# Graph attention with residual and layer norm, fast path plus general fallback

A Trainium2 kernel in raw Bass, and a series of changes to it. Each change is traced through the code, then its result is given.

With B = 8, N = 1024 and D = 128 the work is G = 64 row tiles of 128 rows, taken in QUADS = 16 groups of four; x travels in 32 pairs of tiles. Sync loads x and adjacency and stores results, and gpsimd splits scaled x into two fp16 parts, turns adjacency into an additive mask and normalises. The tensor engine transposes, forms edge scores in PSUM with the mask added, and multiplies probabilities by x; scalar applies the slope and the exponential, and vector merges, adds the residual and gathers statistics. Every engine runs a prologue, steady loops over quads and a tail, ordered against one another by counting semaphores such as `x_split`, `hT_ready`, `edges_ready` and `out_ready`. At the end a fault count over the seen ranges decides whether the slower general path recomputes everything.

## The reference

~~~python
import numpy as np
import jax
import jax.numpy as jnp
def _softmax(x, axis=-1):
    return jax.nn.softmax(x, axis=axis)
def _gelu(x):
    return jax.nn.gelu(x, approximate=True)
def _silu(x):
    return jax.nn.silu(x)
def _sigmoid(x):
    return jax.nn.sigmoid(x)
def _layernorm(x, axis=-1, eps=1e-05):
    m = jnp.mean(x, axis=axis, keepdims=True)
    v = jnp.var(x, axis=axis, keepdims=True)
    return (x - m) / jnp.sqrt(v + eps)
def _scatter_add(tgt, idx, src, axis=0):
    return tgt.at[idx].add(src)
def _segment_sum(src, seg, n):
    return jax.ops.segment_sum(src, seg, n)
kernel_name = 'mk_adj_resnorm_d1_adj_r2_959adb'
def setup_inputs(seed: int=0):
    np.random.seed(seed)
    _w = jnp.asarray
    def _rec_inputs():
        import jax
        import jax.numpy as jnp
        _gk = jax.random.key(seed)
        x = -0.0002928 + 1 * jax.random.normal(jax.random.fold_in(_gk, 1), (8, 1024, 128), jnp.float32)
        _a = jax.random.bernoulli(jax.random.fold_in(_gk, 2), 0.015625, (8, 1024, 1024))
        adj = _a.astype(jnp.int32)
        return (x, adj)
    x, adj = _rec_inputs()
    def _L0_gnn_setup():
        import jax, jax.numpy as jnp
        import numpy as np
        LEAKY_SLOPE = 0.2
        NEG_INF = -9000000000000000.0
        def _edge_scores(h, a_k):
            e = jnp.einsum('bid,bjd->bij', h * a_k[:, 0], h)
            return jax.nn.leaky_relu(e, negative_slope=LEAKY_SLOPE)
        key = jax.random.key(seed)
        k1, k2, k3, k4, k5, k6 = jax.random.split(key, 6)
        B, N, D = (32, 256, 128)
        hidden = jax.random.normal(k1, (B, N, D), dtype=jnp.float32)
        adj = jax.random.randint(k2, (B, N, N), 0, 5, dtype=jnp.int32)
        a_0 = jax.random.normal(k3, (D, 1), dtype=jnp.float32)
        a_1 = jax.random.normal(k4, (D, 1), dtype=jnp.float32)
        a_2 = jax.random.normal(k5, (D, 1), dtype=jnp.float32)
        a_3 = jax.random.normal(k6, (D, 1), dtype=jnp.float32)
        return {'hidden': hidden, 'adj': adj, 'a_0': a_0, 'a_1': a_1, 'a_2': a_2, 'a_3': a_3}
    _L0_gnn_all = _L0_gnn_setup()
    _L0_gnn_in = {k: v for k, v in _L0_gnn_all.items() if k in ('a_0', 'a_1', 'a_2', 'a_3')}
    del _L0_gnn_all
    return {'x': x, 'adj': adj, 'L0_gnn_a_0': _L0_gnn_in['a_0'], 'L0_gnn_a_1': _L0_gnn_in['a_1'], 'L0_gnn_a_2': _L0_gnn_in['a_2'], 'L0_gnn_a_3': _L0_gnn_in['a_3']}
def reference(x, adj, L0_gnn_a_0, L0_gnn_a_1, L0_gnn_a_2, L0_gnn_a_3):
    import jax
    import jax.numpy as jnp
    def _L0_gnn_ref(hidden, adj, a_0, a_1, a_2, a_3):
        import jax, jax.numpy as jnp
        import numpy as np
        LEAKY_SLOPE = 0.2
        NEG_INF = -9000000000000000.0
        def _edge_scores(h, a_k):
            e = jnp.einsum('bid,bjd->bij', h * a_k[:, 0], h)
            return jax.nn.leaky_relu(e, negative_slope=LEAKY_SLOPE)
        h = hidden
        e_0 = _edge_scores(h, a_0)
        e_1 = _edge_scores(h, a_1)
        e_2 = _edge_scores(h, a_2)
        e_3 = _edge_scores(h, a_3)
        scores = jnp.where(adj == 1, e_0, NEG_INF)
        scores = jnp.where(adj == 2, e_1, scores)
        scores = jnp.where(adj == 3, e_2, scores)
        scores = jnp.where(adj == 4, e_3, scores)
        alpha = jax.nn.softmax(scores, axis=-1)
        return jnp.einsum('bij,bjd->bid', alpha, h)
    x = _layernorm(x + _L0_gnn_ref(x, adj, L0_gnn_a_0, L0_gnn_a_1, L0_gnn_a_2, L0_gnn_a_3), axis=-1)
    return x
_drawn_inputs = setup_inputs
def setup_inputs(seed=0):
    import zlib
    import numpy as np
    out = dict(_drawn_inputs(seed))
    spreads = {}
    factors = {}
    for name, (base, spread) in spreads.items():
        noise = np.random.default_rng([zlib.crc32(name.encode()), seed]).standard_normal(out[name].shape)
        drawn = base * np.exp(spread * noise) if base else spread * noise
        out[name] = jnp.asarray(drawn.astype(out[name].dtype))
    for name, factor in factors.items():
        out[name] = (out[name] * factor).astype(out[name].dtype)
    return out
~~~

## The kernel

This version passes the check below.

~~~python
import concourse.bass as bass
from concourse import mybir
from contextlib import ExitStack
F32 = mybir.dt.float32
F16 = mybir.dt.float16
BF16 = mybir.dt.bfloat16
I32 = mybir.dt.int32
ALU = mybir.AluOpType
ACT = mybir.ActivationFunctionType
AX_X = mybir.AxisListType.X
P = 128
SLOPE = 0.2
NEG_INF = -9000000000000000.0
EPS = 1e-05
BANK = 512
KINDS = 4
X_SCALE = 2.0 ** 9
AX_SCALE = 2.0 ** 6
X_LIMIT = 64.0
A_LIMIT = 8.0
E_SCALE = X_SCALE * AX_SCALE
NO_EDGE = 2.0 ** 70
MAX_LIMIT = 1e15
VAR_LIMIT = 1e30
P_LOG_SCALE = 6.931471805599453
def gnn_layer(nc, x, adj, a_all, out):
    B, N, D = x.shape
    T = N // P
    xd = x.rearrange("b (t p) d -> b p t d", p=P)
    adjd = adj.rearrange("b (t p) j -> b t p j", p=P)
    outd = out.rearrange("b (t p) d -> b t p d", p=P)
    ctx = ExitStack()
    with ctx:
        def sb(name, shape, dt=F32):
            return ctx.enter_context(nc.sbuf_tensor(name, shape, dt))
        def ps(name, shape, dt=F32):
            return ctx.enter_context(nc.psum_tensor(name, shape, dt))
        def sem(name):
            return ctx.enter_context(nc.semaphore(name))
        ident = sb("ident", [P, P])
        a_cols = sb("a_cols", [P, KINDS])
        g_x = sb("g_x", [P, T, D])
        g_hT = sb("g_hT", [P, N])
        g_ahT = sb("g_ahT", [P, KINDS, P])
        g_adj = sb("g_adj", [P, N], I32)
        g_is_kind = sb("g_is_kind", [P, KINDS, N], I32)
        g_sloped = sb("g_sloped", [P, N])
        g_leaky = sb("g_leaky", [P, N])
        g_scores = sb("g_scores", [P, N])
        g_probs = sb("g_probs", [P, N])
        g_probsT = sb("g_probsT", [P, T, P])
        g_small = sb("g_small", [P, 16])
        g_stats = sb("g_stats", [P, 6])
        g_y = sb("g_y", [P, D])
        g_o = sb("g_o", [P, D])
        ident_zeroed = sem("ident_zeroed")
        ident_ready = sem("ident_ready")
        a_loaded = sem("a_loaded")
        g_x_loaded = sem("g_x_loaded")
        g_adj_loaded = sem("g_adj_loaded")
        g_xT_ready = sem("g_xT_ready")
        g_hT_ready = sem("g_hT_ready")
        g_ahT_ready = sem("g_ahT_ready")
        g_dve_done = sem("g_dve_done")
        g_edges_ready = sem("g_edges_ready")
        g_sloped_ready = sem("g_sloped_ready")
        g_leaky_ready = sem("g_leaky_ready")
        g_selected = sem("g_selected")
        g_negmax_ready = sem("g_negmax_ready")
        g_probs_ready = sem("g_probs_ready")
        g_probsT_ready = sem("g_probsT_ready")
        g_probsT_copied = sem("g_probsT_copied")
        g_out_ready = sem("g_out_ready")
        g_var_ready = sem("g_var_ready")
        g_std_ready = sem("g_std_ready")
        g_o_ready = sem("g_o_ready")
        g_stored = sem("g_stored")
        g_negmax = g_small[:, 0:1]
        g_sum = g_small[:, 1:2]
        g_rsum = g_small[:, 2:3]
        g_meanvar = g_small[:, 3:5]
        g_vareps = g_small[:, 5:6]
        g_std = g_small[:, 6:7]
        g_rstd = g_small[:, 7:8]
        G = B * T
        QUADS = G // 4
        x_raw = sb("x_raw", [P, 2, 2, D])
        xs = sb("xs", [P, 32, D])
        x_pair = sb("x_pair", [P, 32, 2, D], F16)
        ax = sb("ax", [P, 2, D])
        ax_pair = sb("ax_pair", [P, 8, 2, D], F16)
        a_row = sb("a_row", [P, D])
        x_factor = sb("x_factor", [P, 2, D])
        a_scaled = sb("a_scaled", [P, 2, D])
        hT = sb("hT", [P, 4, 16, P], F16)
        adj_in = sb("adj_in", [P, 4, N], I32)
        mask = sb("mask", [P, 4, N], BF16)
        sloped = sb("sloped", [P, 2, N])
        leaky = sb("leaky", [P, 2, N])
        row_max = sb("row_max", [P, 4])
        exp_bias = sb("exp_bias", [P, 4])
        probs = sb("probs", [P, 2, N])
        prob_sum = sb("prob_sum", [P, 4])
        sum_inv = sb("sum_inv", [P, 4])
        pT_hi = sb("pT_hi", [P, 2, N], F16)
        pT_lo = sb("pT_lo", [P, 2, N], F16)
        y = sb("y", [P, 4, D])
        stats = sb("stats", [P, 4, 6])
        ln = sb("ln", [P, 2, 10, 2])
        power = sb("power", [P, 2])
        y_out = sb("y_out", [P, 2, 2, D])
        ident_bf = sb("ident_bf", [P, P], BF16)
        ident_f16 = sb("ident_f16", [P, P], F16)
        ones = sb("ones", [P, 1])
        seen_max = sb("seen_max", [P, 4])
        seen_min = sb("seen_min", [P, 4])
        seen_x = sb("seen_x", [P, 1])
        seen_a = sb("seen_a", [P, 1])
        seen_var = sb("seen_var", [P, 2])
        chunk_x = sb("chunk_x", [P, 1])
        faults = sb("faults", [P, 16])
        fault_count = sb("fault_count", [P, 1])
        fault_flag = sb("fault_flag", [1, 1], I32)
        ps_edge = ps("ps_edge", [P, 2, N])
        ps_trans = ps("ps_trans", [P, T, P])
        ps_out = ps("ps_out", [P, BANK])
        ps_prep = ps("ps_prep", [P, 4, 2, P], F16)
        ps_edges = ps_edge[:, 0, :]
        consts_ready = sem("consts_ready")
        a_row_loaded = sem("a_row_loaded")
        x_loaded = [sem(f"x_loaded{k}") for k in range(2)]
        adj_loaded = [sem(f"adj_loaded{k}") for k in range(4)]
        ax_ready = sem("ax_ready")
        x_split = sem("x_split")
        prepT_ready = sem("prepT_ready")
        hT_ready = sem("hT_ready")
        mask_ready = sem("mask_ready")
        edges_ready = sem("edges_ready")
        sloped_ready = sem("sloped_ready")
        leaky_ready = sem("leaky_ready")
        bias_ready = sem("bias_ready")
        probs_ready = sem("probs_ready")
        pT_ready = sem("pT_ready")
        hi_ready = sem("hi_ready")
        lo_ready = sem("lo_ready")
        pv_ready = sem("pv_ready")
        inv_ready = sem("inv_ready")
        y_ready = sem("y_ready")
        stats_ready = sem("stats_ready")
        x_checked = sem("x_checked")
        x_joined = sem("x_joined")
        ln_step = sem("ln_step")
        out_ready = sem("out_ready")
        out_stored = [sem(f"out_stored{k}") for k in range(2)]
        pool_chain = sem("pool_chain")
        dve_chain = sem("dve_chain")
        faults_ready = sem("faults_ready")
        faults_summed = sem("faults_summed")
        flag_ready = sem("flag_ready")
        block = ctx.enter_context(nc.Block())
        xq = x.rearrange("b (q s p) d -> (b q) p s d", p=P, s=2)
        outq = out.rearrange("b (q s p) d -> (b q) p s d", p=P, s=2)
        adjg = adj.rearrange("b (t p) j -> (b t) p j", p=P)
        def at(ap, k):
            return ap[bass.ds(k, 1)].rearrange("a ... -> (a ...)") if False else ap[bass.ds(k, 1)]
        def general_sync(sp):
            sp.sem_inc(g_stored, 16)
            with sp.Fori(0, B) as b:
                sp.wait_ge(g_o_ready, b * T + 1)
                sp.dma_start(g_x[:, :, :], xd[bass.ds(b, 1)].rearrange("a p t d -> (a p) t d")).then_inc(g_x_loaded, 16)
                with sp.Fori(0, T) as t:
                    sp.wait_ge(g_ahT_ready, b * T + t + 1)
                    sp.dma_start(g_adj[:, :], adjd[bass.ds(b, 1), bass.ds(t, 1)].rearrange("a c p j -> (a c p) j")).then_inc(g_adj_loaded, 16)
                    sp.wait_ge(g_o_ready, b * T + t + 2)
                    sp.dma_start(outd[bass.ds(b, 1), bass.ds(t, 1)].rearrange("a c p d -> (a c p) d"), g_o[:, :]).then_inc(g_stored, 16)
            sp.wait_ge(g_stored, 16 * B * T + 16)
        def general_tensor(pe):
            pe.sem_inc(g_probsT_ready, 1)
            with pe.Fori(0, B) as b:
                pe.wait_ge(g_x_loaded, b * 16 + 16)
                pe.wait_ge(g_probsT_copied, b * T + 1)
                for t in range(T):
                    last = pe.transpose(ps_trans[:, t, :], g_x[:, t, :], ident[:, :])
                last.then_inc(g_xT_ready, 1)
                pe.wait_ge(g_hT_ready, b + 1)
                pe.nop(nofuse=True)
                with pe.Fori(0, T) as t:
                    pe.wait_ge(g_ahT_ready, b * T + t + 2)
                    for k in range(KINDS):
                        pe.wait_ge(g_leaky_ready, (b * T + t) * KINDS + k + 1)
                        for c in range(0, N, BANK):
                            last = pe.matmul(ps_edges[:, c:c + BANK], g_ahT[:, k, :], g_hT[:, c:c + BANK],
                                             start=True, stop=True)
                        last.then_inc(g_edges_ready, 1)
                    pe.wait_ge(g_probs_ready, b * T + t + 1)
                    for j in range(T):
                        last = pe.transpose(ps_trans[:, j, :], g_probs[:, j * P:(j + 1) * P], ident[:, :])
                    last.then_inc(g_probsT_ready, 1)
                    pe.wait_ge(g_probsT_copied, b * T + t + 2)
                    for j in range(T):
                        last = pe.matmul(ps_out[:, 0:D], g_probsT[:, j, :], g_x[:, j, :],
                                         start=(j == 0), stop=(j == T - 1))
                    last.then_inc(g_out_ready, 1)
        def general_scalar(act):
            with act.Fori(0, B * T) as g:
                for k in range(KINDS):
                    act.wait_ge(g_edges_ready, g * KINDS + k + 1)
                    act.wait_ge(g_leaky_ready, g * KINDS + k + 1)
                    act.activation(g_sloped[:, :], ps_edges[:, :], ACT.Copy, scale=SLOPE).then_inc(g_sloped_ready, 1)
                act.wait_ge(g_negmax_ready, g + 1)
                act.wait_ge(g_probsT_ready, g + 1)
                act.activation(g_probs[:, :], g_scores[:, :], ACT.Exp, bias=g_negmax,
                               accum_out=g_sum).then_inc(g_probs_ready, 1)
                act.wait_ge(g_var_ready, g + 1)
                act.activation(g_std, g_vareps, ACT.Sqrt).then_inc(g_std_ready, 1)
        def general_vector(dve):
            for credited in (g_o_ready, g_ahT_ready, g_leaky_ready, g_probsT_copied):
                dve.sem_inc(credited, 1)
            with dve.Fori(0, B) as b:
                dve.wait_ge(g_xT_ready, b + 1)
                dve.tensor_copy(g_hT[:, :], ps_trans[:, :, :].rearrange("p t d -> p (t d)")).then_inc(g_hT_ready, 1)
                dve.wait_ge(g_hT_ready, b + 1)
                dve.nop(nofuse=True)
                with dve.Fori(0, T) as t:
                    g = b * T + t
                    STEPS = 5
                    dve.wait_ge(g_adj_loaded, g * 16 + 16)
                    dve.memset(g_scores[:, :], NEG_INF)
                    for k in range(KINDS):
                        dve.tensor_scalar(g_ahT[:, k, :], g_hT[:, bass.ds(t * P, P)], a_cols[:, k:k + 1], None, ALU.mult)
                        last = dve.tensor_scalar(g_is_kind[:, k, :], g_adj[:, :], float(k + 1), None, ALU.is_equal)
                    last.then_inc(g_ahT_ready, 1)
                    dve.wait_ge(g_ahT_ready, g + 2)
                    for k in range(KINDS):
                        dve.wait_ge(g_sloped_ready, g * KINDS + k + 1)
                        dve.tensor_tensor(g_leaky[:, :], ps_edges[:, :], g_sloped[:, :], ALU.max).then_inc(g_leaky_ready, 1)
                        dve.wait_ge(g_leaky_ready, g * KINDS + k + 2)
                        dve.nop(nofuse=True)
                        dve.copy_predicated(g_scores[:, :], g_is_kind[:, k, :], g_leaky[:, :]).then_inc(g_selected, 1)
                        dve.wait_ge(g_selected, g * KINDS + k + 1)
                    dve.tensor_reduce(g_negmax, g_scores[:, :], axis=AX_X, op=ALU.max, negate=True).then_inc(g_negmax_ready, 1)
                    dve.wait_ge(g_probsT_ready, g + 2)
                    dve.tensor_copy(g_probsT[:, :, :], ps_trans[:, :, :]).then_inc(g_probsT_copied, 1)
                    dve.reciprocal(g_rsum, g_sum).then_inc(g_dve_done, 1)
                    dve.wait_ge(g_out_ready, g + 1)
                    dve.wait_ge(g_dve_done, g * STEPS + 1)
                    dve.scalar_tensor_tensor(g_y[:, :], ps_out[:, 0:D], g_rsum,
                                             g_x[:, bass.ds(t, 1), :].rearrange("p a d -> p (a d)"),
                                             op0=ALU.mult, op1=ALU.add).then_inc(g_dve_done, 1)
                    dve.wait_ge(g_dve_done, g * STEPS + 2)
                    dve.bn_stats(g_stats[:, :], g_y[:, :]).then_inc(g_dve_done, 1)
                    dve.wait_ge(g_dve_done, g * STEPS + 3)
                    dve.nop(nofuse=True)
                    dve.bn_aggr(g_meanvar, g_stats[:, :]).then_inc(g_dve_done, 1)
                    dve.wait_ge(g_dve_done, g * STEPS + 4)
                    dve.tensor_scalar(g_vareps, g_meanvar[:, 1:2], EPS, None, ALU.add).then_inc(g_var_ready, 1)
                    dve.wait_ge(g_std_ready, g + 1)
                    dve.reciprocal(g_rstd, g_std).then_inc(g_dve_done, 1)
                    dve.wait_ge(g_dve_done, g * STEPS + 5)
                    dve.wait_ge(g_stored, g * 16 + 16)
                    dve.tensor_scalar(g_o[:, :], g_y[:, :], g_meanvar[:, 0:1], g_rstd,
                                      ALU.subtract, ALU.mult).then_inc(g_o_ready, 1)
        def load_adj(eng, g, s, first=False):
            if not first:
                eng.wait_ge(mask_ready, g - 3)
            eng.dma_start(adj_in[:, s, :], adjg[bass.ds(g, 1)].rearrange("a p j -> (a p) j")).then_inc(adj_loaded[s], 16)
        def load_x(eng, q, k, first=False):
            if not first:
                eng.wait_ge(x_split, q - 1)
                eng.wait_ge(x_checked, q - 1)
            eng.dma_start(x_raw[:, k, :, :], xq[bass.ds(q, 1)].rearrange("a p s d -> (a p) s d")).then_inc(x_loaded[k], 16)
        def store_out(eng, q, k):
            eng.wait_ge(out_ready, q + 1)
            eng.dma_start(outq[bass.ds(q, 1)].rearrange("a p s d -> (a p) s d"), y_out[:, k, :, :]).then_inc(out_stored[k], 16)
        def split_pair(pool, q, i, k, first=False):
            slot = (i % 8) * 4 + 2 * k
            ax_slot = (i % 2) * 4 + 2 * k
            n = 6 * q
            xs_q = xs[:, bass.ds(slot, 2), :]
            pool.wait_ge(x_loaded[k], 16 * i + 16)
            pool.tensor_tensor(xs_q, x_raw[:, k, :, :], x_factor[:, :, :], ALU.mult).then_inc(pool_chain, 1)
            pool.wait_ge(pool_chain, n + 1)
            pool.nop(nofuse=True)
            pool.tensor_copy(x_pair[:, bass.ds(slot, 2), 0, :], xs_q).then_inc(pool_chain, 1)
            pool.tensor_tensor(ax[:, :, :], xs_q, a_scaled[:, :, :], ALU.mult).then_inc(pool_chain, 1)
            pool.wait_ge(pool_chain, n + 2)
            pool.tensor_tensor(x_pair[:, bass.ds(slot, 2), 1, :], xs_q, x_pair[:, bass.ds(slot, 2), 0, :], ALU.subtract).then_inc(pool_chain, 1)
            if not first:
                pool.wait_ge(prepT_ready, q - 3)
            pool.wait_ge(pool_chain, n + 3)
            pool.nop(nofuse=True)
            pool.tensor_copy(ax_pair[:, bass.ds(ax_slot, 2), 0, :], ax[:, :, :]).then_inc(pool_chain, 1)
            pool.wait_ge(pool_chain, n + 5)
            pool.tensor_tensor(ax_pair[:, bass.ds(ax_slot, 2), 1, :], ax[:, :, :],
                               ax_pair[:, bass.ds(ax_slot, 2), 0, :], ALU.subtract).then_inc(x_split, 1)
            pool.sem_inc(pool_chain, 1)
        def make_mask(pool, g, i, s, first=False):
            pool.wait_ge(adj_loaded[s], 16 * i + 16)
            if not first:
                pool.wait_ge(edges_ready, g - 3)
            pool.nop(nofuse=True)
            pool.tensor_scalar(mask[:, s, :], adj_in[:, s, :], -1.0, NO_EDGE, ALU.add, ALU.mult).then_inc(mask_ready, 1)
        def prepare_transposes(pe, q, i, k, first=False):
            pe.wait_ge(x_split, q + 1)
            if not first:
                pe.wait_ge(hT_ready, q)
            slot = (i % 8) * 4 + 2 * k
            ax_slot = (i % 2) * 4 + 2 * k
            for s in range(2):
                for m in range(2):
                    pe.transpose(ps_prep[:, m, s, :], x_pair[:, bass.ds(slot + s, 1), m, :].rearrange("p a d -> p (a d)"), ident_f16[:, :])
                    last = pe.transpose(ps_prep[:, 2 + m, s, :], ax_pair[:, bass.ds(ax_slot + s, 1), m, :].rearrange("p a d -> p (a d)"), ident_f16[:, :])
            last.then_inc(prepT_ready, 1)
        def prepare_copy(dve, q, i, k):
            dve.wait_ge(prepT_ready, q + 1)
            slot = (i % 4) * 4 + 2 * k
            dve.tensor_copy(hT[:, :, bass.ds(slot, 2), :], ps_prep[:, :, :, :]).then_inc(hT_ready, 1)
        def edges(pe, g, i, s, b, first=False):
            z = ps_edge[:, s % 2, :]
            tile = (i % 4) * 4 + s
            batch = (b % 2) * T
            pe.wait_ge(hT_ready, b * (T // 2) + T // 2)
            if not first:
                pe.wait_ge(leaky_ready, g - 1)
            for kind, moving in ((2, (0, 1)), (3, (0,))):
                w = hT[:, kind, bass.ds(tile, 1), :].rearrange("p a d -> p (a d)")
                for m in moving:
                    for c in range(N // BANK):
                        pe.matmul(z[:, c * BANK:(c + 1) * BANK], w,
                                  hT[:, m, bass.ds(batch + c * (BANK // P), BANK // P), :].rearrange("p t d -> p (t d)"),
                                  start=(kind == 2 and m == 0), stop=False)
            pe.wait_ge(mask_ready, g + 1)
            for c in range(N // BANK):
                last = pe.matmul(z[:, c * BANK:(c + 1) * BANK], ident_bf[:, :], mask[:, s, c * BANK:(c + 1) * BANK],
                                 start=False, stop=True)
            last.then_inc(edges_ready, 1)
        def slope(act, g, s):
            act.wait_ge(edges_ready, g + 1)
            act.activation(sloped[:, s % 2, :], ps_edge[:, s % 2, :], ACT.Relu, scale=(1.0 - SLOPE) / SLOPE).then_inc(sloped_ready, 1)
        def merge(dve, g, s, first=False):
            dve.wait_ge(sloped_ready, g + 1)
            if not first:
                dve.wait_ge(probs_ready, g - 1)
            dve.nop(nofuse=True)
            dve.tensor_tensor_reduce(out=leaky[:, s % 2, :], in0=ps_edge[:, s % 2, :], in1=sloped[:, s % 2, :],
                                     scale=1.0 / E_SCALE, scalar=-3.0e38, op0=ALU.add, op1=ALU.max,
                                     accum_out=row_max[:, s:s + 1]).then_inc(leaky_ready, 1)
            dve.wait_ge(leaky_ready, g + 1)
            dve.tensor_scalar(exp_bias[:, s:s + 1], row_max[:, s:s + 1], -1.0, P_LOG_SCALE, ALU.mult, ALU.add).then_inc(bias_ready, 1)
        def exponentials(act, g, s, first=False):
            act.wait_ge(bias_ready, g + 1)
            if not first:
                act.wait_ge(pT_ready, g - 1)
            act.activation(probs[:, s % 2, :], leaky[:, s % 2, :], ACT.Exp, bias=exp_bias[:, s:s + 1],
                           accum_out=prob_sum[:, s:s + 1]).then_inc(probs_ready, 1)
        def transposes(pe, g, s, first=False):
            pe.wait_ge(probs_ready, g + 1)
            if not first:
                pe.wait_ge(lo_ready, g)
            for j in range(T):
                last = pe.transpose(ps_trans[:, j, :], probs[:, s % 2, j * P:(j + 1) * P], ident[:, :])
            last.then_inc(pT_ready, 1)
        def split_high(act, g, s, first=False):
            act.wait_ge(pT_ready, g + 1)
            if not first:
                act.wait_ge(pv_ready, g - 1)
            act.activation(pT_hi[:, s % 2, :], ps_trans[:, :, :].rearrange("p t d -> p (t d)"), ACT.Copy).then_inc(hi_ready, 1)
        def split_rest(dve, g, s):
            dve.wait_ge(hi_ready, g + 1)
            dve.tensor_tensor(pT_lo[:, s % 2, :], ps_trans[:, :, :].rearrange("p t d -> p (t d)"), pT_hi[:, s % 2, :],
                              ALU.subtract).then_inc(lo_ready, 1)
        def gather(pe, g, s, b, first=False):
            pe.wait_ge(lo_ready, g + 1)
            if not first:
                pe.wait_ge(y_ready, g)
            batch = (b % 4) * T
            for j in range(T):
                xj = [x_pair[:, bass.ds(batch + j, 1), m, :].rearrange("p a d -> p (a d)") for m in range(2)]
                pj = slice(j * P, (j + 1) * P)
                pe.matmul(ps_out[:, 0:D], pT_hi[:, s % 2, pj], xj[0], start=(j == 0), stop=False)
                pe.matmul(ps_out[:, 0:D], pT_hi[:, s % 2, pj], xj[1], start=False, stop=False)
                last = pe.matmul(ps_out[:, 0:D], pT_lo[:, s % 2, pj], xj[0], start=False, stop=(j == T - 1))
            last.then_inc(pv_ready, 1)
        def residual(dve, g, i, s, first=False):
            dve.wait_ge(probs_ready, g + 1)
            dve.reciprocal(sum_inv[:, s:s + 1], prob_sum[:, s:s + 1]).then_inc(inv_ready, 1)
            dve.wait_ge(pv_ready, g + 1)
            if not first:
                dve.wait_ge(out_ready, 2 * i - 1 + s // 2)
            dve.wait_ge(inv_ready, g + 1)
            dve.scalar_tensor_tensor(y[:, s, :], ps_out[:, 0:D], sum_inv[:, s:s + 1],
                                     xs[:, bass.ds((i % 8) * 4 + s, 1), :].rearrange("p a d -> p (a d)"),
                                     op0=ALU.mult, op1=ALU.add).then_inc(y_ready, 1)
            dve.wait_ge(y_ready, g + 1)
            dve.bn_stats(stats[:, s, :], y[:, s, :]).then_inc(stats_ready, 1)
        def check_maxima(dve, i):
            dve.wait_ge(leaky_ready, 4 * i + 4)
            dve.tensor_tensor(seen_max[:, :], seen_max[:, :], row_max[:, :], ALU.max).then_inc(dve_chain, 1)
            dve.tensor_tensor(seen_min[:, :], seen_min[:, :], row_max[:, :], ALU.min).then_inc(dve_chain, 1)
            dve.wait_ge(dve_chain, 2 * i + 2)
        def check_x(dve, q, i, k, first=False):
            if not first:
                dve.wait_ge(x_joined, q)
            dve.wait_ge(x_loaded[k], 16 * i + 16)
            dve.tensor_reduce(chunk_x[:, :], x_raw[:, k, :, :].rearrange("p s d -> p (s d)"), axis=AX_X, op=ALU.max,
                              apply_absolute_value=True).then_inc(x_checked, 1)
            dve.wait_ge(x_checked, q + 1)
            dve.tensor_tensor(seen_x[:, :], seen_x[:, :], chunk_x[:, :], ALU.max).then_inc(x_joined, 1)
        def normalise(pool, q, i, k, first=False):
            st = [stats[:, 2 * k:2 * k + 2, c] for c in range(6)]
            v = [ln[:, k, c, :] for c in range(10)]
            n = 6 * q
            pool.wait_ge(stats_ready, 2 * q + 2)
            pool.tensor_tensor(v[0], st[1], st[4], ALU.add)
            pool.tensor_tensor(v[1], st[1], st[4], ALU.subtract)
            pool.tensor_tensor(v[2], st[2], st[5], ALU.add).then_inc(ln_step, 1)
            pool.wait_ge(ln_step, n + 1)
            pool.tensor_tensor(v[3], v[1], v[1], ALU.mult)
            pool.tensor_scalar(v[4], v[2], 4.0 / D, 4.0 * EPS * X_SCALE * X_SCALE, ALU.mult, ALU.add).then_inc(ln_step, 1)
            pool.wait_ge(ln_step, n + 2)
            pool.tensor_tensor(v[5], v[3], v[4], ALU.add).then_inc(ln_step, 1)
            pool.wait_ge(ln_step, n + 3)
            pool.tensor_tensor(v[6], v[5], power[:, :], ALU.pow).then_inc(ln_step, 1)
            pool.tensor_tensor(seen_var[:, :], seen_var[:, :], v[5], ALU.add)
            pool.wait_ge(ln_step, n + 4)
            pool.nop(nofuse=True)
            pool.tensor_scalar(v[7], v[6], 2.0, 1.0, ALU.mult, ALU.mult)
            pool.tensor_tensor(v[8], v[0], v[6], ALU.mult).then_inc(ln_step, 1)
            pool.wait_ge(ln_step, n + 5)
            pool.nop(nofuse=True)
            pool.tensor_scalar(v[9], v[8], -1.0, 1.0, ALU.mult, ALU.mult).then_inc(ln_step, 1)
            pool.wait_ge(ln_step, n + 6)
            if not first:
                pool.wait_ge(out_stored[k], 16 * i)
            pool.nop(nofuse=True)
            for s in range(2):
                last = pool.tensor_scalar(y_out[:, k, s, :], y[:, 2 * k + s, :], v[7][:, s:s + 1], v[9][:, s:s + 1],
                                          ALU.mult, ALU.add)
            last.then_inc(out_ready, 1)
        PREP = 5
        def needs_general(eng):
            eng.wait_ge(flag_ready, 1)
            return eng.value_load(fault_flag[0:1, 0:1]) != 0
        @block.sync
        def _(sp):
            sp.dma_start(a_row[:, :], a_all[0].rearrange("d a -> a d").broadcast_to([P, D])).then_inc(a_row_loaded, 16)
            for q in range(2):
                load_x(sp, q, q, first=True)
            for g in range(4):
                load_adj(sp, g, g, first=True)
            for k in range(KINDS):
                sp.dma_start(a_cols[:, k:k + 1], a_all[k]).then_inc(a_loaded, 16)
            for q in range(2, 8):
                load_x(sp, q, q % 2)
            def step(i, with_x, with_out):
                for k in range(2):
                    for s in (2 * k, 2 * k + 1):
                        load_adj(sp, 4 * i + 4 + s, s)
                    if with_out:
                        store_out(sp, 2 * i - 4 + k, k)
                    if with_x:
                        load_x(sp, 2 * i + 8 + k, k)
            step(0, True, False)
            step(1, True, False)
            with sp.Fori(2, QUADS - 4) as i:
                step(i, True, True)
            with sp.Fori(QUADS - 4, QUADS - 1) as i:
                step(i, False, True)
            for i in range(QUADS - 3, QUADS):
                for k in range(2):
                    store_out(sp, 2 * i + k, k)
            for k in range(2):
                sp.wait_ge(out_stored[k], 16 * QUADS)
            with sp.If(needs_general(sp)):
                general_sync(sp)
        @block.gpsimd
        def _(pool):
            pool.memset(ident[:, :], 0.0).then_inc(ident_zeroed, 1)
            pool.memset(power[:, :], -0.5)
            pool.memset(ones[:, :], 1.0)
            pool.memset(x_factor[:, :, :], X_SCALE)
            pool.memset(seen_var[:, :], 0.0)
            pool.memset(seen_max[:, :], 0.0)
            pool.memset(seen_min[:, :], 0.0)
            pool.memset(seen_x[:, :], 0.0)
            pool.wait_ge(ident_zeroed, 1)
            pool.affine_select(out=ident[:, :], in_=ident[:, :], compare_op=ALU.not_equal, fill=1.0, base=0,
                               pattern=[[-1, P]], channel_multiplier=1).then_inc(ident_ready, 1)
            pool.wait_ge(ident_ready, 1)
            pool.tensor_copy(ident_bf[:, :], ident[:, :])
            pool.tensor_copy(ident_f16[:, :], ident[:, :])
            pool.wait_ge(a_row_loaded, 16)
            for s in range(2):
                last = pool.tensor_scalar(a_scaled[:, s, :], a_row[:, :], SLOPE * AX_SCALE / X_SCALE, 1.0, ALU.mult, ALU.mult)
            last.then_inc(consts_ready, 1)
            pool.wait_ge(consts_ready, 1)
            for q in range(4):
                split_pair(pool, q, q // 2, q % 2, first=True)
            for g in range(4):
                make_mask(pool, g, 0, g, first=True)
            for q in range(4, 8):
                split_pair(pool, q, q // 2, q % 2)
            def step(i, with_split, with_norm, first=False):
                for k in range(2):
                    for s in (2 * k, 2 * k + 1):
                        make_mask(pool, 4 * i + 4 + s, i + 1, s)
                    if with_norm:
                        normalise(pool, 2 * i - 2 + k, i - 1, k, first=first)
                    if with_split:
                        split_pair(pool, 2 * i + 8 + k, i + 4, k)
            step(0, True, False)
            step(1, True, True, first=True)
            with pool.Fori(2, QUADS - 4) as i:
                step(i, True, True)
            with pool.Fori(QUADS - 4, QUADS - 1) as i:
                step(i, False, True)
            for i in range(QUADS - 2, QUADS):
                for k in range(2):
                    normalise(pool, 2 * i + k, i, k)
        @block.tensor
        def _(pe):
            pe.wait_ge(consts_ready, 1)
            for q in range(6):
                prepare_transposes(pe, q, q // 2, q % 2, first=(q == 0))
                if q == 3:
                    edges(pe, 0, 0, 0, 0, first=True)
                    edges(pe, 1, 0, 1, 0, first=True)
            edges(pe, 2, 0, 2, 0)
            transposes(pe, 0, 0, first=True)
            def step(i, with_prep, first=False):
                for s in range(4):
                    g = 4 * i + s
                    e = s + 3
                    edges(pe, g + 3, i + e // 4, e % 4, i // 2 if s == 0 else (i + 1) // 2)
                    transposes(pe, g + 1, (s + 1) % 4)
                    gather(pe, g, s, i // 2, first=(first and s == 0))
                    if with_prep and s % 2 == 1:
                        prepare_transposes(pe, 2 * i + 6 + s // 2, i + 3, s // 2)
            step(0, True, first=True)
            with pe.Fori(1, QUADS - 3) as i:
                step(i, True)
            with pe.Fori(QUADS - 3, QUADS - 1) as i:
                step(i, False)
            i = QUADS - 1
            for s in range(4):
                if s == 0:
                    edges(pe, G - 1, i, 3, B - 1)
                if s < 3:
                    transposes(pe, 4 * i + s + 1, s + 1)
                gather(pe, 4 * i + s, s, B - 1)
            pe.wait_ge(faults_ready, 1)
            pe.matmul(ps_out[0:1, 0:1], fault_count[:, :], ones[:, :], start=True, stop=True).then_inc(faults_summed, 1)
            with pe.If(needs_general(pe)):
                general_tensor(pe)
        @block.scalar
        def _(act):
            slope(act, 0, 0)
            slope(act, 1, 1)
            exponentials(act, 0, 0, first=True)
            slope(act, 2, 2)
            split_high(act, 0, 0, first=True)
            def step(i, first=False):
                for s in range(4):
                    g = 4 * i + s
                    exponentials(act, g + 1, (s + 1) % 4, first=(first and s == 0))
                    slope(act, g + 3, (s + 3) % 4)
                    split_high(act, g + 1, (s + 1) % 4, first=(first and s == 0))
            step(0, first=True)
            with act.Fori(1, QUADS - 1) as i:
                step(i)
            g = G - 4
            for s in range(3):
                exponentials(act, g + s + 1, s + 1)
                if s == 0:
                    slope(act, G - 1, 3)
                split_high(act, g + s + 1, s + 1)
            with act.If(needs_general(act)):
                general_scalar(act)
        @block.vector
        def _(dve):
            dve.wait_ge(a_loaded, 16 * KINDS)
            dve.wait_ge(consts_ready, 1)
            dve.tensor_reduce(seen_a[:, :], a_row[:, :], axis=AX_X, op=ALU.max, apply_absolute_value=True)
            for q in range(8):
                check_x(dve, q, q // 2, q % 2, first=(q == 0))
                if q < 6:
                    prepare_copy(dve, q, q // 2, q % 2)
            merge(dve, 0, 0, first=True)
            merge(dve, 1, 1, first=True)
            def step(i, with_prep, with_check, first=False):
                for s in range(4):
                    g = 4 * i + s
                    split_rest(dve, g, s)
                    if s == 2:
                        check_maxima(dve, i)
                    merge(dve, g + 2, (s + 2) % 4)
                    if not (first and s == 0):
                        residual(dve, g - 1, i - 1 if s == 0 else i, (s + 3) % 4, first=first)
                    if with_prep and s % 2 == 1:
                        prepare_copy(dve, 2 * i + 6 + s // 2, i + 3, s // 2)
                    if with_check and s % 2 == 1:
                        check_x(dve, 2 * i + 8 + s // 2, i + 4, s // 2)
            step(0, True, True, first=True)
            with dve.Fori(1, QUADS - 4) as i:
                step(i, True, True)
            with dve.Fori(QUADS - 4, QUADS - 3) as i:
                step(i, True, False)
            with dve.Fori(QUADS - 3, QUADS - 1) as i:
                step(i, False, False)
            i = QUADS - 1
            for s in range(4):
                g = 4 * i + s
                split_rest(dve, g, s)
                if s == 2:
                    check_maxima(dve, i)
                if s < 2:
                    merge(dve, g + 2, s + 2)
                residual(dve, g - 1, i - 1 if s == 0 else i, (s + 3) % 4)
            residual(dve, G - 1, i, 3)
            dve.wait_ge(out_ready, 2 * QUADS)
            dve.wait_ge(dve_chain, 2 * QUADS)
            dve.tensor_scalar(faults[:, 0:4], seen_max[:, :], MAX_LIMIT, None, ALU.is_ge)
            dve.tensor_scalar(faults[:, 4:8], seen_min[:, :], -MAX_LIMIT, None, ALU.is_le)
            dve.tensor_scalar(faults[:, 8:10], seen_var[:, :], VAR_LIMIT, None, ALU.is_lt).then_inc(dve_chain, 1)
            dve.tensor_scalar(faults[:, 10:11], seen_x[:, :], X_LIMIT, None, ALU.is_ge)
            dve.tensor_scalar(faults[:, 11:12], seen_a[:, :], A_LIMIT, None, ALU.is_ge)
            dve.wait_ge(dve_chain, 2 * QUADS + 1)
            dve.tensor_scalar(faults[:, 8:10], faults[:, 8:10], -1.0, 1.0, ALU.mult, ALU.add).then_inc(dve_chain, 1)
            dve.wait_ge(dve_chain, 2 * QUADS + 2)
            dve.tensor_reduce(fault_count[:, :], faults[:, 0:12], axis=AX_X, op=ALU.add).then_inc(faults_ready, 1)
            dve.wait_ge(faults_summed, 1)
            dve.tensor_copy(fault_flag[:, :], ps_out[0:1, 0:1]).then_inc(flag_ready, 1)
            with dve.If(needs_general(dve)):
                general_vector(dve)
def kernel(x, adj, L0_gnn_a_0, L0_gnn_a_1, L0_gnn_a_2, L0_gnn_a_3):
    import numpy as np
    import concourse.bacc as bacc
    from concourse.bass_utils import run_bass_kernel_spmd
    given = {"x": x, "adj": adj, "a_0": L0_gnn_a_0, "a_1": L0_gnn_a_1, "a_2": L0_gnn_a_2, "a_3": L0_gnn_a_3}
    nc = bacc.Bacc("TRN2", target_bir_lowering=False, num_devices=1)
    arrays, aps = {}, {}
    for name, a in given.items():
        a = np.ascontiguousarray(a)
        arrays[f"in_{name}"] = a
        aps[name] = nc.dram_tensor(f"in_{name}", a.shape, mybir.dt.from_np(a.dtype), kind="ExternalInput").ap()
    out = nc.dram_tensor("out", arrays["in_x"].shape, mybir.dt.from_np(arrays["in_x"].dtype), kind="ExternalOutput").ap()
    gnn_layer(nc, aps["x"], aps["adj"], [aps[f"a_{k}"] for k in range(4)], out)
    r = run_bass_kernel_spmd(nc, [arrays], core_ids=[0])
    return r.results[0]["out"]
~~~

## The check

Each version is built for the chip and then run in the instruction-level simulator with its race detector on. The run must end, and the outputs must be finite and agree with the reference within bounds. A version can fail by a data race (a PSUM bank conflict among them), a semaphore race, a deadlock, NaN or inf, wrong values, a read of memory that it has not written, or a refusal by the build. The simulator fills memory that was never written with NaN and refuses most reads of bytes that still belong to an earlier tile.

## Change 1, to the kernel above

This one passes the check and is taken as given; a later change starts from it.

~~~diff
--- before.py
+++ after.py
@@ -587,7 +587,7 @@
                     prepare_copy(dve, q, q // 2, q % 2)
             merge(dve, 0, 0, first=True)
             merge(dve, 1, 1, first=True)
-            def step(i, with_prep, with_check, first=False):
+            def step(i, with_prep, with_check, first=False, second=False):
                 for s in range(4):
                     g = 4 * i + s
                     split_rest(dve, g, s)
@@ -595,7 +595,8 @@
                         check_maxima(dve, i)
                     merge(dve, g + 2, (s + 2) % 4)
                     if not (first and s == 0):
-                        residual(dve, g - 1, i - 1 if s == 0 else i, (s + 3) % 4, first=first)
+                        residual(dve, g - 1, i - 1 if s == 0 else i, (s + 3) % 4,
+                                 first=(first or (second and s == 0)))
                     if with_prep and s % 2 == 1:
                         prepare_copy(dve, 2 * i + 6 + s // 2, i + 3, s // 2)
                     if with_check and s % 2 == 1:
~~~

## Change 2, on top of change 1

~~~diff
--- before.py
+++ after.py
@@ -446,27 +446,28 @@
             sp.dma_start(a_row[:, :], a_all[0].rearrange("d a -> a d").broadcast_to([P, D])).then_inc(a_row_loaded, 16)
             for q in range(2):
                 load_x(sp, q, q, first=True)
+            for k in range(KINDS):
+                sp.dma_start(a_cols[:, k:k + 1], a_all[k]).then_inc(a_loaded, 16)
+            for q in range(2, 6):
+                load_x(sp, q, q % 2)
             for g in range(4):
                 load_adj(sp, g, g, first=True)
-            for k in range(KINDS):
-                sp.dma_start(a_cols[:, k:k + 1], a_all[k]).then_inc(a_loaded, 16)
-            for q in range(2, 8):
+            for q in range(6, 12):
                 load_x(sp, q, q % 2)
             def step(i, with_x, with_out):
                 for k in range(2):
-                    for s in (2 * k, 2 * k + 1):
-                        load_adj(sp, 4 * i + 4 + s, s)
+                    load_adj(sp, 4 * i + 4 + 2 * k, 2 * k)
+                    load_adj(sp, 4 * i + 5 + 2 * k, 2 * k + 1)
+                    if with_x:
+                        load_x(sp, 2 * i + 12 + k, k)
                     if with_out:
-                        store_out(sp, 2 * i - 4 + k, k)
-                    if with_x:
-                        load_x(sp, 2 * i + 8 + k, k)
+                        store_out(sp, 2 * i - 2 + k, k)
             step(0, True, False)
-            step(1, True, False)
-            with sp.Fori(2, QUADS - 4) as i:
+            with sp.Fori(1, QUADS - 6) as i:
                 step(i, True, True)
-            with sp.Fori(QUADS - 4, QUADS - 1) as i:
+            with sp.Fori(QUADS - 6, QUADS - 1) as i:
                 step(i, False, True)
-            for i in range(QUADS - 3, QUADS):
+            for i in range(QUADS - 2, QUADS):
                 for k in range(2):
                     store_out(sp, 2 * i + k, k)
             for k in range(2):
@@ -602,7 +603,8 @@
                     if with_check and s % 2 == 1:
                         check_x(dve, 2 * i + 8 + s // 2, i + 4, s // 2)
             step(0, True, True, first=True)
-            with dve.Fori(1, QUADS - 4) as i:
+            step(1, True, True, second=True)
+            with dve.Fori(2, QUADS - 4) as i:
                 step(i, True, True)
             with dve.Fori(QUADS - 4, QUADS - 3) as i:
                 step(i, True, False)
~~~

The change reorders sync's prologue to load twelve x pairs, shifts its steady loads four pairs and its stores two pairs earlier in the loop, and peels vector step(1). Two things are to be checked: whether store_out and load_x still cover each pair exactly once, and whether the x_split and x_checked waits of prologue load_x calls can be met before the load_adj calls queued behind them are issued.

The prologue calls `load_x` for pairs 0 to 11. `step(0, True, False)` adds 12 and 13, and `sp.Fori(1, QUADS - 6)`, i = 1 to 9, adds 14 to 31. Stores run over pairs 0 to 17 in that loop, 18 to 27 for i = 10 to 14, and 28 to 31 in the tail. Each of the 32 pairs is loaded once and stored once.

In `for q in range(6, 12):` the waits are `x_split` >= q - 1 and `x_checked` >= q - 1. The gpsimd prologue splits and the vector prologue checks pairs 0 to 7, so both reach 8 and pairs 6 to 9 pass; pair 10 needs `x_split` at 9. The ninth increment is `split_pair` of pair 8 in gpsimd `step(0)`, behind `make_mask` of tile 4, which waits for `adj_loaded[0]` >= 32. The prologue gave that semaphore 16. The other 16 come from `load_adj` of tile 4 in sync's `step(0)`, queued behind the load of pair 10.

The Trainium skill's DMA page states that a semaphore wait happens on the issuing sequencer before dispatch, so sync cannot reach that `load_adj`. Sync waits for gpsimd and gpsimd for sync. The steady `load_x` of pair 2 * i + 12 is equally early, but stands behind this stop.

Verdict: it deadlocks.

Result: the version deadlocked.

~~~text
DeadlockException: Deadlock detected!
simulate(): machine quiescent with 11 timeline(s) still parked — deadlock:
  Core 0: PL waits for SP, SP waits for PL.
  The program has branches, so an instruction said to be still to come may never run.
  Core 0: PL is stuck at I-474 (EventSemaphore, just before kernel.py:302): adj_loaded0 (Sem126) is 16 and must be >= 32. SP I-94 (DMACopy, kernel.py:266) would add 16, but comes 4 instructions after I-88, where SP is stuck; 2 more instructions would add to it.
  Core 0: SP is stuck at I-88 (EventSemaphore, just before kernel.py:271): x_split (Sem131) is 8 and must be >= 9. PL I-493 (TensorTensor, kernel.py:294) would add 1, but comes 11 instructions after I-474, where PL is stuck; 5 more instructions would add to it.
[cut]
~~~

## Change 3, to the kernel above

~~~diff
--- before.py
+++ after.py
@@ -587,7 +587,7 @@
                     prepare_copy(dve, q, q // 2, q % 2)
             merge(dve, 0, 0, first=True)
             merge(dve, 1, 1, first=True)
-            def step(i, with_prep, with_check, first=False):
+            def step(i, with_prep, with_check, first=False, second=False):
                 for s in range(4):
                     g = 4 * i + s
                     split_rest(dve, g, s)
@@ -601,7 +601,8 @@
                     if with_check and s % 2 == 1:
                         check_x(dve, 2 * i + 8 + s // 2, i + 4, s // 2)
             step(0, True, True, first=True)
-            with dve.Fori(1, QUADS - 4) as i:
+            step(1, True, True, second=True)
+            with dve.Fori(2, QUADS - 4) as i:
                 step(i, True, True)
             with dve.Fori(QUADS - 4, QUADS - 3) as i:
                 step(i, True, False)
~~~

The change peels i = 1 out of the vector block's first Fori into a direct step(1) call, passing a new parameter, second, that the body does not read. Two things are to be checked: whether residual's out_ready wait is valid and correctly valued when i is the Python integer 1, and whether the peeled call and Fori(2, QUADS - 4) together run every step exactly once.

At i = 1 and s = 0 the call is `residual` for tile 3 with its own i = 0 and slot 3, and `dve.wait_ge(out_ready, 2 * i - 1 + s // 2)` becomes 0 - 1 + 1 = 0. That is not negative and is met at once, the same value the loop expression gives on that trip. At s = 1, 2 and 3 the call rewrites slots 0, 1 and 2 for quad 1 and waits for 1, 1 and 2. `normalise` of pair 0 reads slots 0 and 1 and raises `out_ready` to 1; pair 1 reads slots 2 and 3 and raises it to 2. Each wait therefore names the right reader.

The steps now run as 0, 1, then 2 to 11, 12, 13 to 14, and the tail at 15: sixteen quads, each once. The peeled call copies pairs 8 and 9 and checks pairs 10 and 11. The check of pair 10 waits for `x_loaded[0]` >= 16 * 5 + 16 = 96, its slot's sixth load. Nothing reads `second`, so all semaphore counts agree with those the other engines await.

Verdict: it passes the check.

Result: the version passed the check.

## Change 4, on top of change 3

~~~diff
--- before.py
+++ after.py
@@ -595,7 +595,8 @@
                         check_maxima(dve, i)
                     merge(dve, g + 2, (s + 2) % 4)
                     if not (first and s == 0):
-                        residual(dve, g - 1, i - 1 if s == 0 else i, (s + 3) % 4, first=first)
+                        residual(dve, g - 1, i - 1 if s == 0 else i, (s + 3) % 4,
+                                 first=(first or (second and s == 0)))
                     if with_prep and s % 2 == 1:
                         prepare_copy(dve, 2 * i + 6 + s // 2, i + 3, s // 2)
                     if with_check and s % 2 == 1:
~~~

The change makes the vector block's step pass first=True to residual at s == 0 when second is set, so the peeled step(1) skips one out_ready wait. Two things are to be checked: whether the y[:, 3, :] slot written there has no earlier reader that the wait must protect against, and whether all later residual calls keep their out_ready waits.

In `step(1, True, True, second=True)` at s = 0 the call is `residual` for tile 3 with i = 0 and slot 3. The skipped line, in the version it starts from, waits for 2 * 0 - 1 + 1 = 0, which holds back nothing. `step(0)` calls no `residual` at its s = 0, and at s = 1, 2 and 3 it writes slots 0, 1 and 2. So this is the first write of `y[:, 3, :]` and of `stats[:, 3, :]`. Their first reader outside this call is `normalise` of pair 1, which waits for `stats_ready` >= 4, and the fourth increment is the `bn_stats` inside this same call. No earlier reader exists.

Only `step(1)` sets `second`. At its s = 1, 2 and 3 the expression is False, so slots 0, 1 and 2 wait for `out_ready` >= 1, 1 and 2. The loops over 2 to 14 leave `second` False: in step 2 at s = 0, slot 3 is rewritten after waiting for 2 * 1 - 1 + 1 = 2, the count `normalise` of pair 1 produces. The tail passes no `first`, so its waits stand too.

Verdict: it passes the check.

Result: the version passed the check.
